# A change to a kernel

A Trainium2 kernel in raw Bass. Each change is traced through the code before it is run; then its result is given, and at the end why.

## The inputs

From the reference program:

~~~python
kernel_name = 'mk_decoder_postln_d4_seqx_r8_ed93b0'
~~~

The reference program's inputs, by name, type and shape:

~~~text
x: float32 [4, 512, 128]
ctx_768: float32 [4, 77, 96]
L0_attn_Wq: float32 [128, 128]
L0_attn_gq: float32 [128]
L0_attn_bq: float32 [128]
L0_attn_Wk: float32 [128, 128]
L0_attn_gk: float32 [128]
L0_attn_bk: float32 [128]
L0_attn_Wv: float32 [128, 128]
L0_attn_gv: float32 [128]
L0_attn_bv: float32 [128]
L0_attn_Wp: float32 [128, 128]
L0_attn_bp: float32 [128]
L0_xattn_Wq: float32 [128, 128]
L0_xattn_bq: float32 [128]
L0_xattn_Wkv: float32 [256, 96]
L0_xattn_bkv: float32 [256]
L0_xattn_Wo: float32 [128, 128]
L0_xattn_bo: float32 [128]
L0_ffn_ln1_weight: float32 [128]
L0_ffn_ln1_bias: float32 [128]
L0_ffn_ln2_weight: float32 [128]
L0_ffn_ln2_bias: float32 [128]
L0_ffn_qkv_weight: float32 [192, 128]
L0_ffn_proj_weight: float32 [128, 128]
L0_ffn_router_weight: float32 [8, 128]
L0_ffn_moe_w1: float32 [8, 128, 256]
L0_ffn_moe_w2: float32 [8, 256, 128]
L1_attn_Win: float32 [128, 128]
L1_attn_b_in: float32 [128]
L1_attn_Wg: float32 [128, 128]
L1_attn_bg: float32 [128]
L1_attn_Wout: float32 [128, 128]
L1_attn_bout: float32 [128]
L1_attn_convw: float32 [128, 3]
L1_attn_convb: float32 [128]
L1_attn_A: float32 [128, 16]
L1_attn_Wb: float32 [128, 16]
L1_attn_bb: float32 [16]
L1_attn_Wc: float32 [128, 16]
L1_attn_bc: float32 [16]
L1_attn_Wdt: float32 [128, 128]
L1_attn_bdt: float32 [128]
L1_xattn_Wq: float32 [128, 128]
L1_xattn_bq: float32 [128]
L1_xattn_Wk: float32 [96, 128]
L1_xattn_bk: float32 [128]
L1_xattn_Wv: float32 [96, 128]
L1_xattn_bv: float32 [128]
L1_xattn_Wo: float32 [128, 128]
L1_xattn_bo: float32 [128]
L1_ffn_ln1_w: float32 [128]
L1_ffn_ln2_w: float32 [128]
L1_ffn_wq: float32 [128, 128]
L1_ffn_wk: float32 [128, 128]
L1_ffn_wv: float32 [128, 128]
L1_ffn_wo: float32 [128, 128]
L1_ffn_gate_w: float32 [8, 128]
L1_ffn_w1: float32 [8, 256, 128]
L1_ffn_w2: float32 [8, 128, 256]
L1_ffn_w3: float32 [8, 256, 128]
L2_attn_w_qkv: float32 [128, 16, 192]
L2_attn_b_qkv: float32 [16, 192]
L2_attn_w_out: float32 [16, 64, 128]
L2_attn_b_out: float32 [128]
L2_xattn_Wq: float32 [128, 512]
L2_xattn_Wk: float32 [96, 512]
L2_xattn_Wv: float32 [96, 512]
L2_xattn_Wout: float32 [512, 128]
L2_xattn_bout: float32 [128]
L2_ffn_g1: float32 [128]
L2_ffn_g2: float32 [128]
L2_ffn_wq: float32 [128, 128]
L2_ffn_wk: float32 [128, 32]
L2_ffn_wv: float32 [128, 32]
L2_ffn_wo: float32 [128, 128]
L2_ffn_gate: float32 [128, 4]
L2_ffn_w1: float32 [4, 128, 384]
L2_ffn_w2: float32 [4, 384, 128]
L2_ffn_w3: float32 [4, 128, 384]
L3_attn_Wq: float32 [128, 128]
L3_attn_Wk: float32 [128, 128]
L3_attn_Wv: float32 [128, 128]
L3_attn_Wr: float32 [128, 128]
L3_xattn_Wq: float32 [128, 1024]
L3_xattn_Wk: float32 [96, 1024]
L3_xattn_Wv: float32 [96, 1024]
L3_xattn_Wo: float32 [1024, 128]
L3_xattn_bo: float32 [128]
L3_xattn_q_down: float32 [128, 32]
L3_xattn_q_up: float32 [32, 1024]
L3_xattn_q_alpha: float32 [1]
L3_xattn_k_down: float32 [96, 32]
L3_xattn_k_up: float32 [32, 1024]
L3_xattn_k_alpha: float32 [1]
L3_xattn_v_down: float32 [96, 32]
L3_xattn_v_up: float32 [32, 1024]
L3_xattn_v_alpha: float32 [1]
L3_xattn_o_down: float32 [1024, 32]
L3_xattn_o_up: float32 [32, 128]
L3_xattn_o_alpha: float32 [1]
L3_xattn_Wk_ipa: float32 [96, 1024]
L3_xattn_Wv_ipa: float32 [96, 1024]
L3_ffn_router_weight: float32 [16, 128]
L3_ffn_e_bias: float32 [16]
L3_ffn_gate_w: float32 [16, 64, 128]
L3_ffn_up_w: float32 [16, 64, 128]
L3_ffn_down_w: float32 [16, 128, 64]
L3_ffn_sh_gate_w: float32 [128, 128]
L3_ffn_sh_up_w: float32 [128, 128]
L3_ffn_sh_down_w: float32 [128, 128]
~~~

## The kernel

This version passes the check below. Parts that the changes do not touch are left out, as marked.

~~~python
import math
from contextlib import ExitStack, contextmanager
from dataclasses import dataclass
import numpy as np
import concourse.bass as bass
from concourse import mybir
F32 = mybir.dt.float32
BF16 = mybir.dt.bfloat16
ALU = mybir.AluOpType
ACT = mybir.ActivationFunctionType
AX = mybir.AxisListType
FIRST, LAST = 0, 12
B, N, D = 4, 512, 128
TOK = B * N
TILES = TOK // 128
QT = N // 128
CTX, CD = 77, 96
IPA = 4
NH = 16
# ... lines 20 to 25 left out
BANK_ST, BANK_PV, BANK_V, BANK_A = 2, 4, 6, 7
RING = {"V": (6, 0, 1, 2), "A": (7, 3, 4, 5)}
# ... lines 28 to 39 left out
def half_turn(w, dh):
    v = w.reshape(w.shape[0], -1, 2, dh // 2)
    return v[:, :, ::-1].reshape(w.shape)
def rope_tables(dh):
# ... lines 44 to 46 left out
    cos, sin = np.zeros((128, N), np.float32), np.zeros((128, N), np.float32)
    for r0 in range(0, 128, dh):
        cos[r0:r0 + dh] = np.cos(ang)
        sin[r0:r0 + dh] = np.sin(ang)
        sin[r0:r0 + dh // 2] = -np.sin(ang[:dh // 2])
    return cos, sin
def repeat_heads(w):
    return np.repeat(w.reshape(128, 4, 8), 4, axis=1).reshape(128, 128)
def slopes():
    start = 2.0 ** (-2.0 ** (-(math.log2(NH) - 3)))
    return [8.0 * start * start ** i for i in range(NH)]
# ... lines 58 to 65 left out
def head_mask():
    of_four = np.kron(np.tile(np.eye(4), (4, 1)), np.ones((8, 1)))
    return np.concatenate([np.kron(np.eye(NH), np.ones((8, 1))), of_four], 1)
def half_mask():
    return np.kron(np.eye(2), np.ones((64, 1)))
def pieces(stage, a):
    g = lambda n: a[f"{stage}_{n}"]
    if stage == "L0_attn":
        return dict(wq=g("Wq").T, wk=g("Wk").T, wv=g("Wv").T, wp=g("Wp").T, bp=row(g("bp")),
                    gam=np.stack([g("gq"), g("gk"), g("gv")], 1), bet=np.stack([g("bq"), g("bk"), g("bv")], 1),
                    blocks=np.kron(np.eye(16), np.ones((8, 8))))
    if stage == "L0_xattn":
        wkv, bkv = g("Wkv").reshape(NH, 2, 8, CD), g("bkv").reshape(NH, 2, 8)
        return dict(wq=g("Wq").T, wk=wkv[:, 0].reshape(128, CD).T,
                    wv=wkv[:, 1].reshape(128, CD).T, wo=g("Wo").T,
                    bq=per_head(g("bq")), bk=per_head(bkv[:, 0]), bv=per_head(bkv[:, 1]),
                    bo=over_rows(g("bo")), heads=head_mask())
    if stage == "L0_ffn":
        qkv = g("qkv_weight")
        k, v = (np.repeat(qkv[128 + 32 * i:160 + 32 * i].reshape(4, 8, 128), 4, axis=0).reshape(128, 128).T for i in (0, 1))
        return dict(n1w=g("ln1_weight").reshape(-1, 1), n1b=g("ln1_bias").reshape(-1, 1),
# ... lines 87 to 89 left out
    if stage == "L1_attn":
        return dict(win=g("Win"), wg=g("Wg"), wout=g("Wout"), wdt=g("Wdt"), wbc=np.concatenate([g("Wb"), g("Wc")], 1), a=g("A"),
                    bin=g("b_in").reshape(-1, 1), bg=g("bg").reshape(-1, 1), convw=g("convw"),
                    convb=g("convb").reshape(-1, 1), bdt=g("bdt").reshape(-1, 1),
                    bb=np.broadcast_to(g("bb"), (128, 16)), bc=np.broadcast_to(g("bc"), (128, 16)), bout=row(g("bout")))
    if stage == "L1_xattn":
        return dict(wq=g("Wq"), wk=g("Wk"), wv=g("Wv"), wo=g("Wo"), bq=per_head(g("bq")), bk=per_head(g("bk")),
                    bv=per_head(g("bv")), bo=over_rows(g("bo")), heads=head_mask())
    if stage == "L1_ffn":
        return dict(n1w=g("ln1_w").reshape(-1, 1), n2w=g("ln2_w").reshape(-1, 1),
                    wq=g("wq").T, wk=g("wk").T, wv=g("wv").T, wo=g("wo").T, router=g("gate_w").T,
                    w1=kv_cols(g("w1").transpose(0, 2, 1), 256), w3=kv_cols(g("w3").transpose(0, 2, 1), 256),
                    w2=rows_tiled(g("w2").transpose(0, 2, 1).reshape(-1, 128)))
    if stage == "L2_attn":
        w, b = g("w_qkv").reshape(128, NH, 3, 64), g("b_qkv").reshape(NH, 3, 64)
        q, k, v = (w[:, :, i].reshape(128, 1024) for i in range(3))
# ... lines 106 to 113 stand in the diff
                    bo=over_rows(g("bout")), heads=half_mask())
    if stage == "L2_ffn":
        cos, sin = rope_tables(8)
        return dict(n1w=g("g1").reshape(-1, 1), n2w=g("g2").reshape(-1, 1),
                    wq=g("wq"), wqt=half_turn(g("wq"), 8), wk=repeat_heads(g("wk")), wkt=repeat_heads(half_turn(g("wk"), 8)),
                    wv=g("wv"), wo=g("wo"),
                    router=g("gate"), w1=kv_cols(g("w1"), 384), w3=kv_cols(g("w3"), 384),
                    w2=rows_tiled(g("w2").reshape(-1, 128)), cos=cos, sin=sin)
    if stage == "L3_attn":
        return dict(wq=g("Wq"), wk=g("Wk"), wvt=g("Wv").T, wr=g("Wr"))
    if stage == "L3_xattn":
        alpha = np.concatenate([np.broadcast_to(g(f"{n}_alpha"), (128, 1)) for n in "qkvo"], 1)
        ups = np.concatenate([g("q_up"), g("k_up"), g("v_up")], 0)
# ... lines 127 to 130 left out
        return dict(wqt=rows_tiled(np.ascontiguousarray(g("Wq").T)), wk=g("Wk"), wki=g("Wk_ipa"), wv=g("Wv"), wvi=g("Wv_ipa"),
# ... lines 132 to 134 left out
    return dict(router=g("router_weight").T, ebias=np.broadcast_to(g("e_bias"), (128, 16)),
# ... lines 136 to 152 left out
    before = np.broadcast_to((np.arange(16)[None, :] < np.arange(16)[:, None]).astype(np.float32).reshape(1, 256), (128, 256))
# ... lines 154 to 170 left out
def phase(k):
# ... lines 172 to 174 left out
    for sem in s.names.values():
# ... lines 176 to 183 left out
def load_weights(k, i):
    if i >= LAST:
        return
    cols = k.wd[i].shape[1]
    k.nc.sync.dma_start(k.W[i % 2][:, 0:cols], k.wd[i]).then_inc(k.w_loaded[i], 16)
def normalise(k, i, src, dst, eps, rms=False, scale=None, shift=None, store=False, prefetch=None):
    nc = k.nc
    w, w_ready = weights(k, i)
    P = k.P
    half = TILES // 2
# ... lines 194 to 196 left out
    with ExitStack() as st, phase(k) as (block, s):
        sb = lambda n, *shape: st.enter_context(nc.sbuf_tensor(f"{n}_{k.serial}", [128, *shape], F32))
# ... lines 199 to 201 left out
        def _(sp):
            if prefetch is not None:
                load_weights(k, prefetch)
            if store:
                sp.wait_ge(s("norm_v"), sum(len(t) for t in on_v))
                sp.wait_ge(s("norm_a"), sum(len(t) for t in on_a))
                sp.dma_start(k.out, dst[:]).then_inc(k.stored, 16)
                sp.wait_ge(k.stored, 16)
        def turned(eng, c):
            eng.wait_ge(s("turned"), c + 1)
            return k.XT[:, N * c:N * (c + 1)], P[:, c, :]
# ... lines 213 to 257 left out
        def _(a):
            if scale is not None and not store:
                w_ready(a)
            for h in range(2):
# ... lines 262 to 267 left out
                for t in on_a[h]:
                    a.activation(dst[:, t, :], src[:, t, :], ACT.Identity, scale=rstd[:, t:t + 1],
                                 bias=0.0 if rms else nmr[:, t:t + 1]).then_inc(s("norm_a"), 1)
# ... lines 271 to 274 left out
        def _(pe):
            if not store:
                for c in range(4):
# ... lines 278 to 281 left out
                    last.then_inc(s("turned"), 1)
class Attention:
# ... lines 284 to 318 left out
    def pe(self, pe, s, b):
        k, H, nk, kp = self.k, self.H, self.nk, self.kp
        P, QA, KA, VA, PT = k.P, k.QA, k.KA, k.VA, k.PT
# ... lines 322 to 324 left out
        bank = {"V": BANK_V, "A": BANK_A}
# ... lines 326 to 349 left out
        sb, tb = [0], [0]
        def scores(h, u):
            pe.wait_ge(s("max_done"), b * H * self.units + sb[0] + 1)
            bk = self.s_banks[sb[0] % self.s_ring]
            sb[0] += 1
            q, kk = self.operand(QA, h, R0), self.operand(KA, h, R0)
            if self.units == 1:
                for t in range(QT):
                    last = pe.matmul(P[:, bk, nk * t:nk * (t + 1)], q[:, 128 * t:128 * (t + 1)], kk[:, 0:nk],
                                     start=True, stop=True)
            else:
                w = 128 * (u + 1) if self.causal else nk
                last = pe.matmul(P[:, bk, 0:w], q[:, 128 * u:128 * (u + 1)], kk[:, 0:w], start=True, stop=not self.causal)
                if self.causal:
                    last = pe.matmul(P[:, bk, w - 128:w], k.identb[:], k.maskq[:], start=False, stop=True)
            last.then_inc(s("score"), 1)
        def transposed(h, t):
            n = b * H * self.kt + tb[0]
            bk = BANK_ST + tb[0] % 2
# ... lines 369 to 394 left out
        def values(h, tiles):
            if tiles[0] == 0:
                pe.wait_ge(s("exp_done"), (b * H + h + 1) * self.kt + 2)
            for g in range(self.ns):
                if tiles[0] == 0 and h % self.pg == 0:
                    pe.wait_ge(s("pv_read"), (b * (H // self.pg) + h // self.pg) * self.ns + g + 1)
                p = 32 * (h % self.pg) if self.narrow else 0
                m = 32 if self.narrow else self.vc
                for t in tiles:
                    w = self.width(t)
                    last = pe.matmul(P[p:p + m, BANK_PV + g, N - w:N], VA[:, t, h // self.vrep, m * g:m * (g + 1)],
                                     PT[:, h % self.slots, t, N - w:N], start=t == 0, stop=t == self.kt - 1)
                if tiles[-1] == self.kt - 1:
                    last.then_inc(s("value"), 1)
# ... lines 409 to 485 left out
    def dve(self, v, s, b):
        k, H = self.k, self.H
        P = k.P
        cnt, own, sb = [0], [0], [0]
# ... lines 490 to 501 left out
        for j in self.jobs:
            if j["ch"] != "V":
                continue
            bk = RING["V"][cnt[0] % len(RING["V"])]
# ... lines 506 to 512 left out
            if kind == "cols":
                v.tensor_scalar(j["dst"], ps, j["bias"], None, ALU.add).then_inc(s("v_free"), 1)
            elif kind == "pair":
                v.tensor_copy(j["dst"][0], P[0:64, bk, 0:j["n"]])
                v.tensor_copy(j["dst"][1], P[64:128, bk, 0:j["n"]]).then_inc(s("v_free"), 1)
            elif kind == "halves":
                v.tensor_scalar(j["dst"][0], ps[0:64, :], j["bias"][0:64, :], None, ALU.add)
                v.tensor_scalar(j["dst"][1], ps[64:128, :], j["bias"][64:128, :], None, ALU.add).then_inc(s("v_free"), 1)
            elif kind == "rows":
                v.tensor_copy(j["dst"], ps.rearrange("p (h d) -> p h d", d=self.dh)).then_inc(s("v_free"), 1)
            elif kind == "split":
                parts, bias = j["dst"], 0.0 if j["bias"] is None else j["bias"]
# ... lines 525 to 528 left out
            elif kind == "rope1":
                v.scalar_tensor_tensor(k.R1, ps, j["bias"], j["tab"], ALU.add, ALU.mult).then_inc(s("v_free"), 1)
            elif kind in ("half1", "half2"):
                r = k.PT[:, j["n_pair"] % 2, 0 if kind == "half1" else 1, :]
                v.scalar_tensor_tensor(r, ps, j["bias"], j["tab"], ALU.add, ALU.mult).then_inc(s("v_free"), 1)
                if kind == "half2":
                    v.wait_ge(s("v_free"), b * self.n_v + cnt[0] + 1)
                    r0 = k.PT[:, j["n_pair"] % 2, 0, :]
                    v.tensor_tensor(r0, r0, r, ALU.add).then_inc(s("roped"), 1)
            else:
                step(v.scalar_tensor_tensor(k.R2, ps, j["bias"], j["tab"], ALU.add, ALU.mult))
                step(v.tensor_tensor(k.R1, k.R1, k.R2, ALU.add))
                split(k.R1, j["dst"])
        def maxima(h, u):
            sb[0] += 1
            v.wait_ge(s("score"), b * H * self.units + sb[0])
            bk = self.s_banks[(sb[0] - 1) % self.s_ring]
# ... lines 546 to 578 left out
        def divide(h):
            dh, vc = self.dh, self.vc
            for u in range(self.tr_units):
# ... lines 582 to 585 left out
                if self.narrow:
                    ps = P[:, tr, :].rearrange("p (t h c) -> p t h c", h=GROUP, c=32)
                    g = h // GROUP
                    v.reciprocal(k.rc[:], ps[:, :, :, dh]).then_inc(s("recip"), 1)
                    v.wait_ge(s("recip"), n + 1)
# ... lines 591 to 596 left out
                if self.ns == 1:
                    r = k.rc[:, 0:nt, 0]
                    v.reciprocal(r, ps[:, :, dh]).then_inc(s("recip"), 1)
                    v.wait_ge(s("recip"), n + 1)
                    v.tensor_tensor(o, ps[:, :, 0:dh], r.unsqueeze(2).to_broadcast([128, nt, dh]), ALU.mult).then_inc(s("norm_done"), 1)
                else:
                    r0, r1 = k.rc[:, 0:nt, 0], k.rc[:, 0:nt, 1]
                    v.reciprocal(r0, ps[:, :, dh])
                    v.reciprocal(r1, ps[:, :, 2 * vc - 1]).then_inc(s("recip"), 1)
                    v.wait_ge(s("recip"), 2 * n + 1)
                    t2 = k.seg2[:, 0:nt, :]
                    v.tensor_tensor(o, ps[:, :, 0:dh], r0.unsqueeze(2).to_broadcast([128, nt, dh]), ALU.mult)
                    v.tensor_tensor(t2, ps[:, :, vc:2 * vc - 1], r1.unsqueeze(2).to_broadcast([128, nt, dh]), ALU.mult).then_inc(s("recip"), 1)
                    v.wait_ge(s("recip"), 2 * n + 2)
# ... lines 611 to 623 left out
        for c in range(self.nf):
            if self.ot_ch[c] == "V":
                full()
                v.tensor_copy(k.OT[:, c, :], P[:, RING["V"][c // 2 % 4], :]).then_inc(s("v_free"), 1)
# ... lines 628 to 637 left out
    def act(self, a, s, b):
        k, H = self.k, self.H
        P = k.P
# ... lines 641 to 644 left out
        for j in self.jobs:
            if j["ch"] == "R":
                n = j["n_pair"]
                a.wait_ge(s("roped"), b * self.n_rope + n + 1)
                a.activation(j["dst"][0], k.PT[0:64, n % 2, 0, :], ACT.Copy)
                a.activation(j["dst"][1], k.PT[64:128, n % 2, 0, :], ACT.Copy).then_inc(s("rope_taken"), 1)
            if j["ch"] != "A":
                continue
            bk = RING["A"][cnt[0] % len(RING["A"])]
            full()
            ps = P[0:j["m"], bk, 0:j["n"]]
            if j["kind"] == "cols":
                a.activation(j["dst"], ps, ACT.Identity, bias=j["bias"]).then_inc(s("a_free"), 1)
            elif j["kind"] == "cast":
                a.activation(j["dst"], ps, ACT.Copy).then_inc(s("a_free"), 1)
            elif j["kind"] == "halves":
                a.activation(j["dst"][0], ps[0:64, :], ACT.Identity, bias=j["bias"][0:64, :])
                a.activation(j["dst"][1], ps[64:128, :], ACT.Identity, bias=j["bias"][64:128, :]).then_inc(s("a_free"), 1)
            elif j["kind"] == "pair":
                a.activation(j["dst"][0], P[0:64, bk, 0:j["n"]], ACT.Copy)
                a.activation(j["dst"][1], P[64:128, bk, 0:j["n"]], ACT.Copy).then_inc(s("a_free"), 1)
            else:
                a.activation(j["dst"], ps.rearrange("p (h d) -> p h d", d=self.dh), ACT.Copy).then_inc(s("a_free"), 1)
        tb = [0]
        def exponentials(h):
            for t in range(self.kt):
                tb[0] += 1
                w = self.width(t)
                a.wait_ge(s("clipped" if self.clip else "score_t"), b * H * self.kt + tb[0] + (2 if self.clip else 0))
                if t == 0:
                    a.wait_ge(s("value"), (b * H + h + 1) * self.ns)
                src = k.C2[0:self.kp, h % 2, :] if self.clip else P[0:self.kp, BANK_ST + (tb[0] - 1) % 2, 0:w]
                a.activation(k.PT[0:self.kp, h % self.slots, t, N - w:N], src, ACT.Exp, scale=self.scale).then_inc(s("exp_done"), 1)
        def copy_out(h):
            m = 128 if self.narrow else self.vc
            for g in range(self.ns):
                a.wait_ge(s("value"), (b * H + h + self.slots) * self.ns + g + 1)
                slot = g if self.ns == 2 else h // self.pg % 2
                a.activation(k.OA[0:m, slot, :], P[0:m, BANK_PV + g, :], ACT.Copy).then_inc(s("pv_read"), 1)
# ... lines 684 to 690 left out
        for c in range(self.nf):
            if self.ot_ch[c] == "A":
                full()
                a.activation(k.OT[:, c, :], P[:, RING["A"][c // 2 % 4], :], ACT.Copy).then_inc(s("a_free"), 1)
# ... lines 695 to 699 left out
    def run(self, i, prefetch=None, once=None, kaug=None):
        k, nc = self.k, self.k.nc
        w, w_ready = weights(k, i)
        ctx = self.nk < 128
        n_consts = self.ns + 1 + (1 if ctx or self.narrow else 0)
        with phase(k) as (block, s):
            @block.sync
            def _(sp):
                if self.narrow:
                    sp.dma_start(k.SEL[:, 0], k.sel_in[0]).then_inc(s("select"), 16)
                    sp.dma_start(k.SEL[:, 1], k.sel_in[1]).then_inc(s("select"), 16)
                if prefetch is not None:
                    load_weights(k, prefetch)
                if kaug is not None:
                    sp.wait_ge(s("keys_zero"), 1)
                    sp.dma_start(k.KA[64:64 + self.aug, 0:self.H, 0:self.nk], kaug).then_inc(s("kaug"), 16)
# ... lines 716 to 733 left out
            def _(v):
                w_ready(v)
                self.dve_start(v, s)
                if ctx:
                    v.memset(k.PT[64:128, :, :, :], 0.0).then_inc(s("zeros"), 1)
# ... lines 739 to 778 left out
def narrow_jobs(k, w, kv, nk, vcols, rope=False):
# ... lines 780 to 792 left out
    for t in range(-(-nk // 128)):
# ... lines 794 to 799 left out
        jobs.append(dict(ch="A", kind="rows", m=kp, n=vcols, mms=mms, dst=k.VA[0:kp, t, 0:vcols // 8, 0:8]))
    for side, dst, parts, n in ((0, k.QA, k.PQ, N), (1, k.KA, k.PK, nk)):
        for p in range(NH // 2):
            d = dst[:, p, 0:n] if side == 0 else (dst[0:64, 2 * p, 0:n], dst[64:128, 2 * p + 1, 0:n])
            jobs.append(dict(ch="A" if side == 0 else "VA"[p % 2], kind="cast" if side == 0 else "halves", m=128, n=n, dst=d, bias=k.max_rows,
                             needs=(side + 1) * (2 if rope else 1),
# ... lines 806 to 809 left out
def attention_buffers(k, narrow, nk, heads, vheads, vc, clip=False, rope=False, segments=False):
    kt = -(-nk // 128)
    with ExitStack() as st:
        k.serial += 1
        def sb(name, shape, dt=F32):
            return st.enter_context(k.nc.sbuf_tensor(f"{name}_{k.serial}", shape, dt))
# ... lines 816 to 819 left out
        k.PT = sb("PT", [128, 4 if narrow and kt == QT else 2, kt, N])
        nf = heads * (8 if narrow else 64) // 128
        k.O = sb("O", [128, QT, nf * 128])
        k.OT = k.PT[:].rearrange("p a t n -> p (a t) n") if nf == 2 * kt else sb("OT", [128, nf, N])
        if narrow:
            k.MB, k.MF = sb("MB", [128, QT, NH // 2, 128], BF16), sb("MF", [128, QT, NH])
            k.SEL = sb("SEL", [128, 2, NH // 2 * 3 * 128], BF16)
            k.PQ, k.PK = sb("PQ", [128, 3, N], BF16), sb("PK", [128, 3, nk], BF16)
            k.R1 = sb("R1", [128, N])[:]
            k.R2 = sb("R2", [128, N])[:] if rope else None
# ... lines 830 to 842 left out
def ffn_attention(k, i, causal, rope, vrep):
    w, _ = weights(k, i)
    vh = NH // vrep
    with attention_buffers(k, True, N, NH, vh, 32, rope=rope):
        Attention(k, NH, 8, N, 8 ** -0.5, causal=causal, vrep=vrep, jobs=narrow_jobs(k, w, "x", N, vh * 8, rope=rope),
                  wo=w["wo"], src=k.X, dst=k.Hs, static=self_static(k)).run(i, prefetch=i + 1)
def l2_attn(k, i):
    nc, P = k.nc, k.P
    w, w_ready = weights(k, i)
    PAIRS = NH // 2
    ITEMS = B * PAIRS
    SC = 192 ** -0.5
    BANK_S, BANK_T, BANK_O, BANK_Y, BANK_P = 0, 2, 4, 6, 7
# ... lines 856 to 865 stand in the diff
            return k.XT[:, N * b:N * (b + 1)] if t is None else k.XT[:, N * b + 128 * t:N * b + 128 * (t + 1)]
        def cols(n):
            g = n % PAIRS
            return slice(128 * g, 128 * (g + 1))
        def piece(n, h, u):
# ... lines 871 to 879 stand in the diff
            for g in range(PAIRS):
                last = pe.matmul(P[:, BANK_Y, 0:128], w["bv"][:, g:g + 1].to_broadcast([128, 128]), w["wo"][:, 128 * g:128 * (g + 1)],
# ... lines 882 to 896 stand in the diff
            def turn(n, j):
                u = QT - 1 - j
                pe.wait_ge(s("shares"), QT * n + j + 1)
                pe.wait_ge(s("t_out"), 2 * (QT * n + j))
                for h in range(2):
                    for t in range(u + 1):
                        last = pe.transpose(P[:, BANK_T + h, 128 * t:128 * (t + 1)], piece(n, h, u)[:, 128 * t:128 * (t + 1)], k.ident[:])
                last.then_inc(s("turned"), 1)
            def scores(n, j):
                u = QT - 1 - j
                pe.wait_ge(s("roped"), 2 * n + 2)
                pe.wait_ge(s("biased"), 2 * (QT * n + j))
                wd = 128 * (u + 1)
                for h in range(2):
                    r = slice(64 * h, 64 * h + 64)
                    last = pe.matmul(P[:, BANK_S + h, 0:wd], QR[r, n % 2, 128 * u:128 * (u + 1)], KR[r, n % 2, 0:wd], start=True, stop=True)
                last.then_inc(s("score"), 1)
            def weighted(n, t):
                if t == 0:
                    pe.wait_ge(s("t_out"), 2 * QT * (n + 1))
                    if n >= 2:
# ... lines 918 to 924 stand in the diff
            def result(n):
                b, g = n // PAIRS, n % PAIRS
                pe.wait_ge(s("o_out"), n + 1)
                if g == 0:
                    pe.wait_ge(s("added"), b) if b else pe.wait_ge(s("const_out"), 1)
                for t in range(QT):
# ... lines 931 to 971 stand in the diff
                v.wait_ge(s("exp"), 2 * (QT * n + j + 1))
                if n >= 2:
                    v.wait_ge(s("shares"), QT * (n - 2) + j + 1)
                v.reciprocal(RC[:, n % 2, u, :], SM[:, n % 2, u, :]).then_inc(s("recip"), 1)
            def add(b):
                v.wait_ge(s("y"), PAIRS * (b + 1))
                if b == 0:
# ... lines 979 to 996 stand in the diff
                u = QT - 1 - j
                a.wait_ge(s("turned"), QT * n + j + 1)
                if n >= 2:
                    a.wait_ge(s("o"), n - 1)
                for h in range(2):
                    a.activation(PT[:, n % 2, h, 0:u + 1, 128 * u:128 * (u + 1)],
                                 P[:, BANK_T + h, 0:128 * (u + 1)].rearrange("p (t q) -> p t q", q=128), ACT.Copy).then_inc(s("t_out"), 1)
            def exponentials(n, j):
                u = QT - 1 - j
                if n >= 2:
                    a.wait_ge(s("recip"), QT * (n - 2) + j + 1)
                for h in range(2):
# ... lines 1009 to 1043 stand in the diff
                for h in range(2):
# ... lines 1045 to 1058 stand in the diff
    with k.nc.sbuf_tensor("al", [128, 4], F32) as al, phase(k) as (block, s):
        @block.tensor
        def _(pe):
            w_ready(pe)
            for c in range(8):
                last = pe.matmul(P[:, c // 4, 128 * (c % 4):128 * (c % 4 + 1)], w["ups"][0:RANK, 128 * c:128 * (c + 1)], w["downs"][0:RANK, :],
                                 start=True, stop=True)
                if c % 4 == 3:
                    last.then_inc(s("product"), 1)
            for n in (1, 2):
                r = slice(RANK * n, RANK * (n + 1))
                for u in range(2):
                    pe.matmul(P[0:CD, 2 * n + u, :], w["downs"][r, 0:CD], w["ups"][r, 512 * u:512 * (u + 1)],
                              start=True, stop=True).then_inc(s("product"), 1)
# ... lines 1073 to 1078 left out
        def _(v):
            w_ready(v)
            v.tensor_scalar(al[:], w["alpha"], 1.0 / RANK, None, ALU.mult).then_inc(s("al"), 1)
            v.wait_ge(s("al"), 1)
            for n in range(8):
                name, rows = (("wqt", 128), ("wk", CD), ("wv", CD), ("wo", 128))[n // 2]
# ... lines 1085 to 1108 left out
def context_attention(k, i, c):
    nc, P = k.nc, k.P
    w, w_ready = weights(k, i)
    U, UB, H, SC = c.units, c.in_batch, c.heads, c.dh ** -0.5
# ... lines 1113 to 1134 left out
    with ExitStack() as st, phase(k) as (block, s):
        sb = lambda n, *sh: st.enter_context(nc.sbuf_tensor(f"x{n}_{k.serial}", [128, *sh], F32))
        ED = 3 if c.narrow else 2
        E, PT, VP = sb("e", ED, 16, CTX), sb("pt", 2, 10, 128), sb("vp", 2, 10, 128)
        PN = E if c.narrow else sb("pn", ED, 16 * CTX)
        MX, SM, RC = (sb(n, 2, len(c.segs), 16) for n in ("mx", "sm", "rc"))
# ... lines 1141 to 1150 left out
        def turned(e, n):
            t, a, rows, _ = chunks[n]
            if c.narrow:
                return e.rearrange("p h j -> p (h j)")[:, a:a + rows]
            at = 64 * (H * t + 2 * a) if rows == 128 else 1024 + LEFT * (H * t + a)
            return e[:, at:at + rows]
# ... lines 1157 to 1162 left out
        def _(pe):
            w_ready(pe)
            for n, o in enumerate(outs):
                kind, p = o[0], int(o[1:] or 0)
                cols = slice(128 * p, 128 * (p + 1))
# ... lines 1168 to 1170 left out
                if len(c.segs) == 1:
                    pe.matmul(dst, w["w" + kind][:, cols], k.CT[:, 0, :], start=True, stop=True).then_inc(s("prep"), 1)
                else:
                    pe.matmul(dst, w["w" + kind][:, cols], k.CT[:, 1, :], start=True, stop=False)
                    pe.matmul(dst, w["w" + kind + "i"][:, cols], k.CT[:, 2, :], start=False, stop=True).then_inc(s("prep"), 1)
            pe.wait_ge(s("prep_a"), len(outs) // 2)
            pe.wait_ge(s("prep_v"), len(outs) // 2)
            def keys(b):
                if at[f"keys {b}"]:
                    pe.wait_ge(s("t_free"), at[f"keys {b}"])
                if c.narrow:
                    pe.matmul(P[:, 4, :], w["wq"], k.XT[:, N * b:N * (b + 1)], start=True, stop=True).then_inc(s("t_full"), 1)
# ... lines 1183 to 1189 left out
            def values(b):
                pe.wait_ge(s("t_free"), at[f"values {b}"])
                pe.wait_ge(s("built_v"), b + 1)
                for n in range(folded):
                    bk, cols = bank(n)
                    r = rows_of[n]
                    if c.narrow:
                        mms = [(VB[:, b % 2].rearrange("p h j -> p (h j)")[:, 128 * n:128 * n + r], w["wo"])]
                    elif n < c.pairs:
                        mms = [(VM[:, b % 2, n, :], w["wo"][:, 128 * n:128 * (n + 1)])]
                    else:
                        h0, hs = left[n - c.pairs]
                        mms = [(VL[:, b % 2, H * LEFT * p + LEFT * h0:H * LEFT * p + LEFT * (h0 + hs)], w["wo"][:, 128 * p:128 * (p + 1)])
                               for p in range(h0 // 2, (h0 + hs + 1) // 2)]
                    for m, (l, r_) in enumerate(mms):
                        last = pe.matmul(P[0:r, bk, cols], l, r_, start=m == 0, stop=m == len(mms) - 1)
                last.then_inc(s("t_full"), 1)
            def scores(n):
                b = n // UB
                if n % UB == 0:
                    pe.wait_ge(s("t_free"), at[f"keys {b}"] + 1)
                    if c.narrow:
                        pe.wait_ge(s("built_k"), b + 1)
                for f in range(2):
                    if n:
                        pe.wait_ge(s("sub"), 2 * (n - 1) + f + 1)
                    for m in (2 * f, 2 * f + 1):
                        t, h0 = n * c.per + 4 * m // H, 4 * m % H
                        if c.narrow:
                            rows = slice(32 * m, 32 * m + 32)
                            l = QB[rows, b % 2, 128 * (t % QT):128 * (t % QT + 1)]
                            r = KB[rows, b % 2]
                        else:
                            l, r = k.XT[:, 128 * t:128 * (t + 1)], KP[:, b % 2, CTX * h0:CTX * (h0 + 4)]
                        last = pe.matmul(P[:, m, 0:4 * CTX], l, r, start=True, stop=True)
                    last.then_inc(s("s_full"), 1)
            def turn(n):
                pe.wait_ge(s("t_free"), at[f"turn {n}"])
                pe.wait_ge(s("shares"), n + 1)
                for m, ch in enumerate(chunks):
                    bk, cols = bank(m)
                    last = pe.transpose(P[0:ch[2], bk, cols], turned(PN[:, n % ED], m), k.ident[:])
                last.then_inc(s("t_full"), 1)
            def result(n):
                pe.wait_ge(s("t_free"), at[f"turn {n}"] + 1)
                if n % UB == 0:
                    pe.wait_ge(s("t_free"), at[f"values {n // UB}"] + 1)
                if n:
                    pe.wait_ge(s("added"), n)
                for t in range(c.per):
                    mine = [m for m, ch in enumerate(chunks) if ch[0] == t]
                    for m in mine:
                        r = chunks[m][2]
                        last = pe.matmul(P[:, 7, 128 * t:128 * (t + 1)], PT[0:r, n % 2, m, :], VP[0:r, n // UB % 2, chunks[m][3], :],
                                         start=m == mine[0], stop=m == mine[-1])
                last.then_inc(s("y"), 1)
# ... lines 1246 to 1265 left out
        def _(a):
            w_ready(a)
            for n, o in enumerate(outs):
                if n % 2 == 0:
                    d, src, bias = prepared(a, n, o)
                    if bias is None:
                        a.activation(d, src, ACT.Copy).then_inc(s("prep_a"), 1)
                    else:
                        a.activation(d, src, ACT.Identity, bias=bias).then_inc(s("prep_a"), 1)
            def keys(b):
# ... lines 1276 to 1278 left out
                if c.narrow:
                    a.activation(QB[:, b % 2, :], P[:, 4, :], ACT.Identity, bias=w["bq"]).then_inc(s("t_free"), 1)
                elif H == 16:
                    a.activation(KP[:, b % 2, 0:12 * CTX].rearrange("p (u j) -> p u j", u=2), P[:, 4:6, 0:6 * CTX], ACT.Copy)
                    a.activation(KP[:, b % 2, 12 * CTX:], P[:, 6, 0:4 * CTX], ACT.Copy).then_inc(s("t_free"), 1)
                else:
                    a.activation(KP[:, b % 2, :].rearrange("p (u j) -> p u j", u=2), P[:, 4:6, 0:4 * CTX], ACT.Copy).then_inc(s("t_free"), 1)
# ... lines 1286 to 1289 left out
            def values(b):
                a.wait_ge(s("t_full"), at[f"values {b}"] + 1)
                if b >= 2:
                    a.wait_ge(s("y"), UB * (b - 1))
                whole = [n for n in range(folded) if rows_of[n] == 128]
                last = out_of(VP[:, b % 2], whole, 128)
                for n in range(len(whole), folded):
                    last = out_of(VP[:, b % 2], [n], rows_of[n])
                last.then_inc(s("t_free"), 1)
            def turn(n):
                a.wait_ge(s("t_full"), at[f"turn {n}"] + 1)
                if n >= 2:
                    a.wait_ge(s("y"), n - 1)
                last = out_of(PT[:, n % 2], full, 128)
                if len({chunks[m][2] for m in part}) == 1:
                    last = out_of(PT[:, n % 2], part, chunks[part[0]][2])
                else:
                    for m in part:
                        last = out_of(PT[:, n % 2], [m], chunks[m][2])
                last.then_inc(s("t_free"), 1)
            def exponentials(n):
                for f in range(2):
                    a.wait_ge(s("sub"), 2 * n + f + 1)
                    e = E[:, n % ED, 8 * f:8 * f + 8, :].rearrange("p h j -> p (h j)")
                    a.activation(e, e, ACT.Exp, scale=SC).then_inc(s("exp"), 1)
# ... lines 1315 to 1327 left out
        def _(v):
            w_ready(v)
            for n, o in enumerate(outs):
                if n % 2 == 1:
                    d, src, bias = prepared(v, n, o)
                    if bias is None:
                        v.tensor_copy(d, src).then_inc(s("prep_v"), 1)
                    else:
                        v.tensor_scalar(d, src, bias, None, ALU.add).then_inc(s("prep_v"), 1)
            nm, ns = [0], [0]
            def maximum(n, f):
# ... lines 1339 to 1341 left out
                if c.narrow and n >= ED:
                    v.wait_ge(s("t_full"), at[f"turn {n - ED}"] + 1)
                elif n >= ED:
                    v.wait_ge(s("shares"), n - ED + 1)
# ... lines 1346 to 1364 left out
            def add(n):
                v.wait_ge(s("y"), n + 1)
                if n == 0:
                    v.wait_ge(s("biased"), 1)
                x = k.X[:, c.per * n:c.per * (n + 1), :].rearrange("p t d -> p (t d)")
                v.tensor_tensor(x, x, P[:, 7, 0:128 * c.per], ALU.add).then_inc(s("added"), 1)
            for n in range(U + LAG_X):
                if 0 <= n - LAG_X < U:
                    add(n - LAG_X)
                if n < U:
# ... lines 1375 to 1379 left out
                    if n >= 2:
                        v.wait_ge(s("shares"), n - 1)
                    v.reciprocal(RC[:, n % 2], SM[:, n % 2]).then_inc(s("recip"), 1)
        @block.gpsimd
        def _(g):
# ... lines 1385 to 1403 left out
            def build_values(b):
# ... lines 1405 to 1411 left out
                for f in range(2):
                    half = w["heads"][:, f:f + 1]
# ... lines 1414 to 1416 left out
            def shares(n):
                g.wait_ge(s("recip"), n + 1)
                over = lambda m, n_: RC[:, n % 2, m].unsqueeze(2).to_broadcast([128, 16, n_])
                e = E[:, n % ED]
                if c.narrow:
                    g.tensor_tensor(e, e, over(0, CTX), ALU.mult).then_inc(s("shares"), 1)
                    return
                if n >= ED:
                    g.wait_ge(s("t_full"), at[f"turn {n - ED}"] + 1)
                p = PN[:, n % ED]
                g.tensor_tensor(p[:, 0:1024].rearrange("p (h j) -> p h j", j=64), e[:, :, 0:64], over(0, 64), ALU.mult)
                rest = p[:, 1024:].rearrange("p (h j) -> p h j", j=LEFT)
                for m, (k0, k1) in enumerate(c.segs):
                    k0 = max(k0, 64)
                    last = g.tensor_tensor(rest[:, :, k0 - 64:k1 - 64], e[:, :, k0:k1], over(m, k1 - k0), ALU.mult)
                last.then_inc(s("shares"), 1)
# ... lines 1433 to 1445 left out
def l0_attn(k, i):
    nc, P = k.nc, k.P
    w, w_ready = weights(k, i)
    with ExitStack() as st, phase(k) as (block, s):
        sb = lambda n, sh: st.enter_context(nc.sbuf_tensor(n, sh, F32))
        S = [sb(f"l0_{n}", [128, TOK]) for n in "qkv"]
# ... lines 1452 to 1525 left out
        def _(a):
            for j in range(3):
# ... lines 1528 to 1530 left out
                for c in range(4):
                    a.activation(S[j][:, N * c:N * (c + 1)], P[:, bank0[j] + c, :], ACT.Sigmoid, scale=col[:, j, 3:4],
                                 bias=col[:, j, 5:6]).then_inc(s("sig"), 1)
def l0_ffn_attention(k, i):
    nc, P = k.nc, k.P
    w, w_ready = weights(k, i)
    pairs = [(q, t) for q in range(B) for t in range(q + 1)]
    first = [q * (q + 1) // 2 for q in range(B + 1)]
    with ExitStack() as st, phase(k) as (block, s):
        sb = lambda n, sh: st.enter_context(nc.sbuf_tensor(n, sh, F32))
        QKV = sb("f_qkv", [128, 2, B, 384])
        PR, SC, RD = sb("f_pr", [128, len(pairs), 128]), sb("f_sc", [128, len(pairs), NH]), sb("f_rd", [128, B, NH])
        MX, O, OT = sb("f_mx", [128, B, NH]), sb("f_o", [128, 2, B, 128]), sb("f_ot", [128, 2, N])
# ... lines 1544 to 1630 left out
def l1_attn(k, i):
    nc, P = k.nc, k.P
    w, w_ready = weights(k, i)
    NS = 16
    with ExitStack() as st, phase(k) as (block, s):
        sb = lambda n, sh: st.enter_context(nc.sbuf_tensor(n, sh, F32))
        XC, C1, C2, XS = sb("m_xc", [128, N + 2]), sb("m_c1", [128, N]), sb("m_c2", [128, N]), sb("m_xs", [128, N])
        AB, RE, DT, DTX, Z = (sb(f"m_{n}", [128, N]) for n in ("ab", "re", "dt", "dtx", "z"))
        DA, BX, H, HC = (sb(f"m_{n}", [128, 2, N]) for n in ("da", "bxx", "h", "hc"))
# ... lines 1640 to 1768 left out
def l3_attn(k, i):
    nc, P = k.nc, k.P
    w, w_ready = weights(k, i)
    SC = 128 ** -0.5
    with ExitStack() as st, phase(k) as (block, s):
        sb = lambda n, sh: st.enter_context(nc.sbuf_tensor(n, sh, F32))
        PK, E, WT = (sb(f"a_{n}", [128, B, QT, 128]) for n in ("pk", "e", "wt"))
        MX, SM, GQ, GK, WR, WM = sb("a_mx", [128, 2, B, QT]), sb("a_sm", [128, 2, B, QT]), sb("a_gq", [128, B, 128]), \
# ... lines 1777 to 1840 left out
                    v.tensor_tensor(WT[:, b, :, :], WT[:, b, :, :], E[:, b, :, :], ALU.mult).then_inc(s("weighted"), 1)
# ... lines 1842 to 1847 left out
                v.tensor_tensor(WM[:, b, :], P[:, b, 256:384], w["wq"], ALU.add).then_inc(s("wm"), 1)
# ... lines 1849 to 1852 left out
def route(k, i, E, mode):
    nc, P = k.nc, k.P
    w, w_ready = weights(k, i)
    with ExitStack() as st, phase(k) as (block, s):
        sb = lambda n, sh: st.enter_context(nc.sbuf_tensor(n, sh, F32))
# ... lines 1858 to 1931 left out
def experts(k, i, units, gated, func, hidden_in=None):
    nc, P = k.nc, k.P
    w, w_ready = weights(k, i)
# ... lines 1935 to 1939 left out
        sb = lambda n, sh: st.enter_context(nc.sbuf_tensor(f"{n}_{k.serial}", sh, F32))
# ... lines 1941 to 2042 left out
    nc, P = k.nc, k.P
# ... lines 2044 to 2077 left out
    k.nc, k.x_in, k.const_in, k.ctx_in, k.alibi, k.wd, k.where, k.out, k.serial = nc, x, const, ctx, alibi, wd, where, out, 0
    sb = lambda n, sh, dt=F32: nc.alloc_sbuf_tensor(n, sh, dt)
# ... lines 2080 to 2083 left out
    k.ident, k.before = k.cst[:, 0:128], k.cst[:, 384:640].rearrange("p (i j) -> p i j", j=16)
# ... lines 2085 to 2087 left out
    k.P = nc.alloc_psum_tensor("P", [128, 8, 512], F32)
# ... lines 2089 to 2148 left out
def kernel(**inputs):
# ... lines 2150 to 2169 left out
    alibi = d["alibi"].rearrange("p (h k) -> p h k", k=N)
# ... lines 2171 to 2174 left out
~~~

## The check

Each version is built for the chip and then run in the instruction-level simulator with its race detector on. The run must end, and the outputs must be finite and agree with the reference within bounds. A version can fail by a data race, a semaphore race, a deadlock, NaN or inf, wrong values, a read of memory that it has not written, or a refusal by the build. The simulator fills memory that was never written with NaN and refuses most reads of bytes that still belong to an earlier tile. The race detector takes semaphore waits and drains, with what follows from them, as order. Queue order serves between TensorE's matmuls and transposes, except in the row-tile case below; on another engine it does not order a compute instruction's write after an earlier compute instruction's read, whatever the distance. It also counts as data races, when nothing orders them, two engines on one PSUM bank and 32-partition quadrant, reads included; two matmuls from different row tiles of one tiling mode into one bank and quadrant; and two Pool instructions in which different Q7 cores both read or both write the same 16 partitions, the cores being counted from each operand's start partition. A wait on an engine's compute instruction covers its earlier compute instructions. Most reads of SBUF or PSUM bytes last written under another tensor's name are refused, padding included.

## Change 1, to the kernel above

~~~diff
--- before.py
+++ after.py
@@ -106,8 +106,8 @@
         bq, bk, bv = (b[:, i].reshape(1, 1024) for i in range(3))
         cos, sin = rope_tables(64)
         cols = lambda r: r.reshape(8, 128).T
-        return dict(wq=q, wqt=half_turn(q, 64), wk=k, wkt=half_turn(k, 64), wv=v,
-                    bq=cols(bq), bqt=cols(half_turn(bq, 64)), bk=cols(bk), bkt=cols(half_turn(bk, 64)), bv=cols(bv),
+        return dict(wq=q, wk=k, wv=v,
+                    bq=cols(bq), bk=cols(bk), bv=cols(bv),
                     wo=rows_tiled(g("w_out").reshape(1024, 128)), bo=over_rows(g("b_out")), cos=cos, sin=sin)
     if stage == "L2_xattn":
         return dict(wqt=rows_tiled(np.ascontiguousarray(g("Wq").T)), wk=g("Wk"), wv=g("Wv"), wo=rows_tiled(g("Wout")),
@@ -856,10 +856,11 @@
     start = [0, 128, 384, 768, 1280]
     with ExitStack() as st, phase(k) as (block, s):
         sb = lambda n, *sh: st.enter_context(nc.sbuf_tensor(f"d_{n}", [128, *sh], F32))
-        BT = sb("bt", NH, N)
+        BT = sb("bt", 4, 2, N)
         E, PT = sb("e", 2, 2, 1280), sb("pt", 2, 2, QT, N)
-        QR, KR, HALF = sb("qr", 2, N), sb("kr", 2, N), sb("half", 2, 2, N)
-        VP, OT = sb("vp", 4, QT, 128), sb("ot", 2, N)
+        QR, KR, RAW, MOVED = sb("qr", 2, N), sb("kr", 2, N), sb("raw", 2, 2, N), sb("moved", 2, 2, N)
+        BY_COS, BY_SIN = sb("by_cos", 2, 2, N), sb("by_sin", 2, N)
+        VP, OT = sb("vp", 3, QT, 128), sb("ot", 2, N)
         MN, SM, RC, CO = sb("mn", 2, QT, 2), sb("sm", 2, QT, 2), sb("rc", 2, QT, 2), sb("co", 128)
         def of_batch(n, t=None):
             b = n // PAIRS
@@ -871,9 +872,23 @@
             return E[:, n % 2, h, start[u]:start[u + 1]]
         @block.sync
         def _(sp):
-            for g in range(PAIRS):
-                sp.dma_start(BT[:, 2 * g:2 * g + 2, :], k.alibi[:, 2 * g:2 * g + 2, :]).then_inc(s(f"bias_{g}"), 16)
+            def distance(n):
+                if n >= 4:
+                    sp.wait_ge(s("biased"), 2 * QT * (n - 3))
+                g = n % PAIRS
+                sp.dma_start(BT[:, n % 4, :, :], k.alibi[:, 2 * g:2 * g + 2, :]).then_inc(s(f"bias_{n % 4}"), 16)
+            for n in range(4):
+                distance(n)
             load_weights(k, i + 1)
+            for n in range(ITEMS):
+                if 4 <= n + 1 < ITEMS:
+                    distance(n + 1)
+                for m in range(2):
+                    sp.wait_ge(s("raw"), 2 * n + m + 1)
+                    if n >= 2:
+                        sp.wait_ge(s("by_sin"), 2 * (n - 2) + m + 1)
+                    for r in range(4):
+                        sp.dma_start(MOVED[32 * r:32 * r + 32, n % 2, m, :], RAW[32 * (r ^ 1):32 * (r ^ 1) + 32, n % 2, m, :]).then_inc(s(f"moved_{n % 2}{m}"), 16)
         @block.tensor
         def _(pe):
             w_ready(pe)
@@ -882,15 +897,19 @@
                                  start=g == 0, stop=g == PAIRS - 1)
             last.then_inc(s("const"), 1)
             def projected(n, m):
-                if m == 1:
-                    pe.wait_ge(s("v_out"), n + 1)
-                elif 4 * n + m:
-                    pe.wait_ge(s("half"), 4 * n + m)
                 if m == 0 and n:
-                    pe.wait_ge(s("v_out"), n)
-                pe.matmul(P[:, BANK_P, :], w[("wq", "wqt", "wk", "wkt")[m]][:, cols(n)], of_batch(n), start=True, stop=True).then_inc(s("proj"), 1)
+                    pe.wait_ge(s("by_cos"), 2 * n)
+                    pe.wait_ge(s("raw"), 2 * n)
+                elif m == 1 and n >= 2:
+                    pe.wait_ge(s("v_out"), n - 1)
+                elif m == 1:
+                    pe.wait_ge(s("by_cos"), 2 * n + 1)
+                    pe.wait_ge(s("raw"), 2 * n + 1)
+                pe.matmul(P[:, BANK_P, :], w[("wq", "wk")[m]][:, cols(n)], of_batch(n), start=True, stop=True).then_inc(s("proj"), 1)
             def values(n):
-                pe.wait_ge(s("half"), 4 * n + 1)
+                q = min(2 * (n + 2) + 1, 2 * ITEMS)
+                pe.wait_ge(s("by_cos"), q)
+                pe.wait_ge(s("raw"), q)
                 for t in range(QT):
                     last = pe.matmul(P[:, BANK_P, 128 * t:128 * (t + 1)], of_batch(n, t), w["wv"][:, cols(n)], start=True, stop=True)
                 last.then_inc(s("v"), 1)
@@ -918,7 +937,7 @@
                         pe.wait_ge(s("o_out"), n - 1)
                 for h in range(2):
                     r = slice(64 * h, 64 * h + 64)
-                    last = pe.matmul(P[r, BANK_O + n % 2, 128 * t:N], VP[:, n % 4, t, r], PT[:, n % 2, h, t, 128 * t:N],
+                    last = pe.matmul(P[r, BANK_O + n % 2, 128 * t:N], VP[:, n % 3, t, r], PT[:, n % 2, h, t, 128 * t:N],
                                      start=t == 0, stop=t == QT - 1)
                 if t == QT - 1:
                     last.then_inc(s("o"), 1)
@@ -931,41 +950,46 @@
                     last = pe.matmul(P[:, BANK_Y, 128 * t:128 * (t + 1)], OT[:, n % 2, 128 * t:128 * (t + 1)], w["wo"][:, 128 * g:128 * (g + 1)],
                                      start=g == 0 and t == 0, stop=g == PAIRS - 1 and t == QT - 1)
                 last.then_inc(s("y"), 1)
-            for n in range(ITEMS + 4):
+            for n in range(ITEMS + 5):
                 for j in range(QT):
-                    if n < ITEMS:
-                        projected(n, j)
+                    if j % 2 == 0 and n < ITEMS:
+                        projected(n, j // 2)
+                    if 0 <= n - 3 < ITEMS:
+                        turn(n - 3, j)
                     if 0 <= n - 2 < ITEMS:
-                        turn(n - 2, j)
-                    if 0 <= n - 1 < ITEMS:
-                        scores(n - 1, j)
-                    if j == 0 and n < ITEMS:
-                        values(n)
-                    if j == 1 and 0 <= n - 4 < ITEMS:
-                        result(n - 4)
-                    if 0 <= n - 3 < ITEMS:
-                        weighted(n - 3, j)
+                        scores(n - 2, j)
+                    if j == 1 and 0 <= n - 2 < ITEMS:
+                        values(n - 2)
+                    if j == 1 and 0 <= n - 5 < ITEMS:
+                        result(n - 5)
+                    if 0 <= n - 4 < ITEMS:
+                        weighted(n - 4, j)
         @block.vector
         def _(v):
             w_ready(v)
             v.wait_ge(s("const"), 1)
             v.tensor_tensor(CO[:], P[:, BANK_Y, 0:128], w["bo"], ALU.add).then_inc(s("const_out"), 1)
-            def rope(n, m):
-                v.wait_ge(s("proj"), 4 * n + m + 1)
+            def by_cos(n, m):
+                v.wait_ge(s("proj"), 2 * n + m + 1)
+                if n >= 2:
+                    v.wait_ge(s("roped"), 2 * (n - 2) + m + 1)
+                v.scalar_tensor_tensor(BY_COS[:, n % 2, m, :], P[:, BANK_P, :], w[("bq", "bk")[m]][:, n % PAIRS:n % PAIRS + 1], w["cos"],
+                                       ALU.add, ALU.mult).then_inc(s("by_cos"), 1)
+            def by_sin(n, m):
+                v.wait_ge(s(f"moved_{n % 2}{m}"), 64 * (n // 2 + 1))
                 if n:
-                    v.wait_ge(s("roped"), 2 * (n - 1) + m // 2 + 1)
-                bias = w[("bq", "bqt", "bk", "bkt")[m]][:, n % PAIRS:n % PAIRS + 1]
-                v.scalar_tensor_tensor(HALF[:, m // 2, m % 2, :], P[:, BANK_P, :], bias, w[("cos", "sin")[m % 2]], ALU.add, ALU.mult).then_inc(s("half"), 1)
+                    v.wait_ge(s("roped"), 2 * (n - 1) + m + 1)
+                v.tensor_tensor(BY_SIN[:, m, :], MOVED[:, n % 2, m, :], w["sin"], ALU.mult).then_inc(s("by_sin"), 1)
             def biased(n, j):
                 u = QT - 1 - j
                 v.wait_ge(s("score"), QT * n + j + 1)
-                if n < PAIRS and j == 0:
-                    v.wait_ge(s(f"bias_{n}"), 16)
+                if j == 0:
+                    v.wait_ge(s(f"bias_{n % 4}"), 16 * (n // 4 + 1))
                 if n >= 2:
                     v.wait_ge(s("turned"), QT * (n - 2) + j + 1)
                 wd = 128 * (u + 1)
                 for h in range(2):
-                    v.tensor_tensor_reduce(piece(n, h, u), P[:, BANK_S + h, 0:wd], BT[:, 2 * (n % PAIRS) + h, N - wd:N], -SC, 3e38,
+                    v.tensor_tensor_reduce(piece(n, h, u), P[:, BANK_S + h, 0:wd], BT[:, n % 4, h, N - wd:N], -SC, 3e38,
                                            ALU.add, ALU.min, MN[:, n % 2, u, h:h + 1]).then_inc(s("biased"), 1)
             def recip(n, j):
                 u = QT - 1 - j
@@ -979,18 +1003,20 @@
                     v.wait_ge(s("offset"), 1)
                 x = k.X[:, QT * b:QT * (b + 1), :].rearrange("p t d -> p (t d)")
                 v.tensor_tensor(x, x, P[:, BANK_Y, :], ALU.add).then_inc(s("added"), 1)
-            for n in range(ITEMS + 5):
+            for n in range(ITEMS + 6):
                 for j in range(QT):
-                    if n < ITEMS:
-                        rope(n, j)
-                    if 0 <= n - 1 < ITEMS:
-                        biased(n - 1, j)
-                    if j >= 1 and 0 <= n - 1 < ITEMS:
-                        recip(n - 1, j - 1)
-                    if j == 0 and 0 <= n - 2 < ITEMS:
-                        recip(n - 2, QT - 1)
-                    if j == 2 and n >= 4 and (n - 4) % PAIRS == PAIRS - 1 and n - 4 < ITEMS:
-                        add((n - 4) // PAIRS)
+                    if j % 2 == 0 and n < ITEMS:
+                        by_cos(n, j // 2)
+                    if j % 2 == 0 and 0 <= n - 1 < ITEMS:
+                        by_sin(n - 1, j // 2)
+                    if 0 <= n - 2 < ITEMS:
+                        biased(n - 2, j)
+                    if j >= 1 and 0 <= n - 2 < ITEMS:
+                        recip(n - 2, j - 1)
+                    if j == 0 and 0 <= n - 3 < ITEMS:
+                        recip(n - 3, QT - 1)
+                    if j == 2 and n >= 5 and (n - 5) % PAIRS == PAIRS - 1 and n - 5 < ITEMS:
+                        add((n - 5) // PAIRS)
         @block.scalar
         def _(a):
             def turned(n, j):
@@ -1009,35 +1035,43 @@
                     a.wait_ge(s("biased"), 2 * (QT * n + j) + h + 1)
                     a.activation(piece(n, h, u), piece(n, h, u), ACT.Exp, scale=-1.0, bias=MN[:, n % 2, u, h:h + 1],
                                  accum_out=SM[:, n % 2, u, h:h + 1]).then_inc(s("exp"), 1)
+            def raw(n, m):
+                a.wait_ge(s("proj"), 2 * n + m + 1)
+                if n >= 2:
+                    a.wait_ge(s(f"moved_{n % 2}{m}"), 64 * (n // 2))
+                a.activation(RAW[:, n % 2, m, :], P[:, BANK_P, :], ACT.Identity, bias=w[("bq", "bk")[m]][:, n % PAIRS:n % PAIRS + 1]).then_inc(s("raw"), 1)
             def values(n):
                 a.wait_ge(s("v"), n + 1)
-                if n >= 4:
-                    a.wait_ge(s("o"), n - 3)
-                a.activation(VP[:, n % 4, :, :].rearrange("p t d -> p (t d)"), P[:, BANK_P, :], ACT.Copy).then_inc(s("v_out"), 1)
+                if n >= 3:
+                    a.wait_ge(s("o"), n - 2)
+                a.activation(VP[:, n % 3, :, :].rearrange("p t d -> p (t d)"), P[:, BANK_P, :], ACT.Copy).then_inc(s("v_out"), 1)
             def outputs(n):
                 a.wait_ge(s("o"), n + 1)
                 if n >= 2:
                     a.wait_ge(s("y"), n - 1)
                 a.activation(OT[:, n % 2, :], P[:, BANK_O + n % 2, :], ACT.Copy).then_inc(s("o_out"), 1)
-            for n in range(ITEMS + 5):
+            w_ready(a)
+            for n in range(ITEMS + 6):
                 for j in range(QT):
-                    if j == 0 and 0 <= n - 4 < ITEMS:
-                        outputs(n - 4)
+                    if j % 2 == 0 and n < ITEMS:
+                        raw(n, j // 2)
+                    if j == 0 and 0 <= n - 5 < ITEMS:
+                        outputs(n - 5)
+                    if 0 <= n - 3 < ITEMS:
+                        turned(n - 3, j)
                     if 0 <= n - 2 < ITEMS:
-                        turned(n - 2, j)
-                    if 0 <= n - 1 < ITEMS:
-                        exponentials(n - 1, j)
-                    if j == 0 and n < ITEMS:
-                        values(n)
+                        exponentials(n - 2, j)
+                    if j == 1 and 0 <= n - 2 < ITEMS:
+                        values(n - 2)
         @block.gpsimd
         def _(g):
             g.wait_ge(s("const_out"), 1)
             g.tensor_tensor(k.X[:], k.X[:], CO[:].unsqueeze(1).to_broadcast([128, TILES, D]), ALU.add).then_inc(s("offset"), 1)
             def rope(n, m):
-                g.wait_ge(s("half"), 4 * n + 2 * m + 2)
+                g.wait_ge(s("by_sin"), 2 * n + m + 1)
                 if n >= 2:
                     g.wait_ge(s("score"), QT * (n - 1))
-                g.tensor_tensor((QR, KR)[m][:, n % 2, :], HALF[:, m, 0, :], HALF[:, m, 1, :], ALU.add).then_inc(s("roped"), 1)
+                g.tensor_tensor((QR, KR)[m][:, n % 2, :], BY_COS[:, n % 2, m, :], BY_SIN[:, m, :], ALU.add).then_inc(s("roped"), 1)
             def shares(n, j):
                 u = QT - 1 - j
                 g.wait_ge(s("recip"), QT * n + j + 1)
@@ -1045,14 +1079,14 @@
                     e = piece(n, h, u)
                     last = g.tensor_tensor(e, e, RC[:, n % 2, u, h:h + 1].to_broadcast([128, 128 * (u + 1)]), ALU.mult)
                 last.then_inc(s("shares"), 1)
-            for n in range(ITEMS + 2):
+            for n in range(ITEMS + 3):
                 for j in range(QT):
-                    if j >= 1 and 0 <= n - 1 < ITEMS:
-                        shares(n - 1, j - 1)
-                    if j == 0 and 0 <= n - 2 < ITEMS:
-                        shares(n - 2, QT - 1)
-                    if j % 2 == 1 and n < ITEMS:
-                        rope(n, j // 2)
+                    if j >= 1 and 0 <= n - 2 < ITEMS:
+                        shares(n - 2, j - 1)
+                    if j == 0 and 0 <= n - 3 < ITEMS:
+                        shares(n - 3, QT - 1)
+                    if j % 2 == 1 and 0 <= n - 1 < ITEMS:
+                        rope(n - 1, j // 2)
 def merge_low_rank(k, i):
     w, w_ready = weights(k, i)
     P = k.P
~~~

### Trace

1. The hunks, in order.
- `pieces`, L2_attn: drops `wqt`, `wkt`, `bqt`, `bkt`.
- Buffers: `BT` shrinks to [4,2,N]; `HALF` gives way to `RAW`, `MOVED`, `BY_COS` [2,2,N] and `BY_SIN` [2,N]; `VP` has 3 slots.
- Sync: `distance(n)` streams the bias into `BT[n % 4]` on `bias_0..3`; four DMAs per (n, m) copy `RAW` to `MOVED` with 32-partition groups swapped, on `moved_{n % 2}{m}`.
- TensorE `projected`, `values`: two projections per item into `BANK_P` (7), waits on `by_cos`, `raw`, `v_out`.
- `weighted`: `VP[n % 3]`.
- TensorE loop: new lags. VectorE: `by_cos`, `by_sin` replace `rope`; `biased` reads `BT[n % 4]`.
- VectorE loop: new lags.
- ScalarE: new `raw` reading `BANK_P`, `w_ready(a)`, `values` on 3 slots, new lags.
- GpSimd: `rope` adds `BY_COS` and `BY_SIN`; new lags.

2. Removed names. The printed l2_attn uses `wq`, `wk`, `wv`, `wo`, `bq`, `bk`, `bv`, `bo`, `cos`, `sin`, all still packed. With `cols = lambda r: r.reshape(8, 128).T`, column g holds the bias of pair g, and `n % PAIRS` selects it.

3. Space per partition, N = 512 fp32 = 2 KiB. Before: BT 32, QR+KR 8, HALF 8, VP 8 KiB = 56 KiB. After: BT 16, QR+KR 8, RAW 8, MOVED 8, BY_COS 8, BY_SIN 4, VP 6 = 58 KiB. Growth is 2 KiB; the global allocations are in left-out lines, so no total can be formed.

4. Values of the rotation. `half_turn(w, 64)` swaps the two 32-column halves of each head. In the projected layout those columns are partitions, so `r ^ 1` swaps 0-31 with 32-63 and 64-95 with 96-127: the same permutation. `RAW` holds projection plus bias, so `MOVED` equals the old `wqt` product plus `bqt`. `BY_SIN = MOVED * sin` matches the old `HALF[:, m, 1]`. All SBUF inputs of `by_sin` start at partition 0.

5. Readers of `BANK_P` after a projection. ITEMS = 32. `projected(0, 0)` has no wait (n = 0, m = 0) and raises `proj` to 1.
- VectorE `by_cos(0, 0)`: `v.wait_ge(s("proj"), 2 * n + m + 1)`, value 1; the `roped` wait is skipped for n < 2. It reads `P[:, BANK_P, :]`, all 128 partitions.
- ScalarE `raw(0, 0)`: `a.wait_ge(s("proj"), 2 * n + m + 1)`, value 1; the `moved` wait is skipped for n < 2. It reads `P[:, BANK_P, :]`, all 128 partitions.

Question: does anything order these two reads? Before `raw(0, 0)` ScalarE executes only `w_ready(a)` and the `proj` wait. Before `by_cos(0, 0)` VectorE executes `w_ready(v)`, the `const` wait, the `CO` add on bank 6 and the `proj` wait. ScalarE never waits on `by_cos`. VectorE never waits on `raw`; its first path to `raw` outside TensorE runs through `moved` in `by_sin`, which first comes at iteration 1, after `by_cos(0, 0)`.

6. Is there an order through TensorE? `proj` = 1 comes from a matmul issued before either read, and TensorE waits on `by_cos` and `raw` only before the next projection. That orders both reads before the next write, not against each other. The old code had one reader per fill of bank 7: `rope` on VectorE after a projection, `values` on ScalarE after the V matmuls. The check counts two engines on one PSUM bank and quadrant as a race, reads included, and the Trainium skill, PSUM — Partial Sum Buffer, states that a ScalarE read with a VectorE read on one bank and quadrant raises the collision error. The pair at n = 0, m = 0 is unordered on every schedule, in all four quadrants. The same holds at a middle trip: at n = 10, m = 0 both wait `proj` ≥ 21, with extra waits `roped` ≥ 17 and `moved_00` ≥ 320, both about item 8.

7. Writers of `BANK_P`. TensorE order in iteration n: `projected(n,0)`, `values(n-2)`, `projected(n,1)`.
- `projected(0,1)` waits `by_cos`, `raw` ≥ 1; `projected(1,0)` ≥ 2; `projected(1,1)` ≥ 3; `projected(2,0)` ≥ 4.
- `values(0)` at iteration 2: q = 5, the readers of `projected(2,0)`. `projected(2,1)` waits `v_out` ≥ 1, raised by ScalarE `values(0)`.
- Tail: `values(30)` and `values(31)` both have q = min(65 or 67, 64) = 64. `values(31)` overwrites the bank that ScalarE `values(30)` reads, with no `projected` between to wait on `v_out`. Before it, TensorE `turn(30, 1)` at iteration 33 waits `t_out` ≥ 2·(120+1) = 242, raised by ScalarE `turned(30, 0)` at iteration 33, later on ScalarE than `values(30)` at iteration 32. A wait on a compute instruction covers earlier compute instructions of that engine, so this closes.

8. `RAW` and `MOVED`. Sync waits `raw` ≥ 2n+m+1 before copying, and each (n, m) adds 4·16 = 64. `by_sin(0,0)` waits `moved_00` ≥ 64, `by_sin(2,0)` ≥ 128. `raw(2,0)` waits `moved_00` ≥ 64 before rewriting slot 0. Sync at n = 2 waits `by_sin` ≥ m+1, which itself followed the 64 wait, so increments to 128 come after that VectorE wait; they also follow `raw` ≥ 5, hence ScalarE's wait at 64. Only whole batches are waited for.

9. `BT` ring. `distance(4)` waits `biased` ≥ 8, the end of item 0, before refilling slot 0; `biased(4,0)` waits `bias_0` ≥ 32. It is issued at sync n = 3, before the moves of item 3. `biased(0,*)` runs at VectorE iteration 2 and needs `by_sin(1,*)` from sync n = 1; no cycle arises. The last, `distance(31)`, waits 2·4·28 = 224 ≤ 256.

10. `BY_COS`, `BY_SIN`, `VP`. `by_cos(2,0)` waits `roped` ≥ 1, the GpSimd read of slot 0. `by_sin(1,0)` waits `roped` ≥ 1, the read of `BY_SIN[:, 0]`. GpSimd `rope` waits only on `by_sin`, and `by_cos(n,m)` precedes `by_sin(n,m)` on VectorE by one iteration, so the wait covers it. ScalarE `values(3)` at iteration 5, j = 1 waits `o` ≥ 1, raised by `weighted(0,3)` at TensorE iteration 4.

11. Deadlock probe. `scores(0,0)` at iteration 2 needs `roped` ≥ 2: GpSimd iteration 1, j = 3, fed by `by_sin(0,1)` at VectorE iteration 1, j = 2. `turn(0,0)` at iteration 3 needs `shares` ≥ 1 from iteration 2, j = 1. Each points to an earlier slot.

12. Weighing. Arithmetic, rings and semaphore counts close in steps 4 and 7 to 11. The open fault is steps 5 and 6: `by_cos(0,0)` on VectorE and `raw(0,0)` on ScalarE read bank 7 released by the same `proj` ≥ 1, with no wait between them. It occurs at the first item of l2_attn on every schedule. A space refusal from 2 KiB growth is possible but unsupported by the printed lines. The forecast is a PSUM bank conflict reported as a data race.

Verdict before the run: it fails with a data race (chance of passing: 3 in 100).

### Result

The version failed with a data race.

~~~text
PsumBankConflict: PSUM bank conflict (core 0): Activation READ(P) and the earlier DVE READ(P) both use PSUM bank 7, partitions 0-31, and nothing orders them: the earlier instruction is DVE instruction #1971 and engine Activation is only synchronized with DVE instructions through #1969.
Prior Instruction I-10964 : DVE TensorScalarPtr wait:S[count12]>=1 out=[dt.float32@d_by_cos_set:[[2048, 128], [1, 512]]] in=[dt.float32@P_set+3584:[[4096, 128], [1, 512]], dt.float32@W0_set+3072:[[8582, 128], [1, 1]], dt.float32@W0_set+4248:[[8582, 128], [1, 512]]] op0=AluOpType.add reverse0=False op1=AluOpType.mult reverse1=False apply_transpose=False is_tensor_scalar_addr=False is_scalar_tensor_tensor=True is_tensor_tensor_scan=False negate_second_output=False  update:S[count13]++1
Current Instruction I-12266 : ACT Activation wait:S[count12]>=1 out=[dt.float32@d_raw_set:[[2048, 128], [1, 512]]] in=[dt.float32@P_set+3584:[[4096, 128], [1, 512]], dt.float32@W0_set+3072:[[8582, 128], [1, 1]], 1, 0] func=ActivationFunctionType.Identity  update:S[count4]++1
~~~

## Trying a fix

Steps 5 and 6 found this fault. The DVE prior is `by_cos(0, 0)` and the Activation current is `raw(0, 0)`: both wait count12 ≥ 1 (`proj`) and read bank 7. `raw` needs a wait on its own `by_cos`, for every item.

~~~diff
--- before.py
+++ after.py
@@ -1038,4 +1038,5 @@
             def raw(n, m):
                 a.wait_ge(s("proj"), 2 * n + m + 1)
+                a.wait_ge(s("by_cos"), 2 * n + m + 1)
                 if n >= 2:
                     a.wait_ge(s(f"moved_{n % 2}{m}"), 64 * (n // 2))
~~~

Each `raw(n, m)` now follows `by_cos(n, m)`, so bank 7 has one reader at a time. The risk is a cycle: `by_cos(n, 1)` follows `recip(n-2, 0)`, which needs `exponentials(n-2, 0)`, issued at j = 0 before `raw(n, 1)` at j = 2; `by_cos(n, 0)` needs only ScalarE work of iteration n-1. The next `by_cos` follows a projection that waits on `raw`, so the count is safe. Space is unchanged; a hidden second fault remains possible. Chance of passing: 88 in 100.

The patched version passed the check.

The run confirms the one added wait in `raw`; the patched version was not run on a chip. It cures the fault and gives up the overlap of the two reads, which the bank forbids; the change stays whole. The forecast's "The next `by_cos` follows a projection that waits on `raw`" is false for m = 1, n ≥ 2: `projected` waits on `v_out` there, and `values(n - 2)` before it waits on `raw`. The count stays safe.

## Why change 1 failed

Two engines must not access one PSUM bank and quadrant unordered, reads included; the check states it, and the Trainium skill, PSUM — Partial Sum Buffer, agrees. The kernel before the change had one reader per fill of bank 7: `rope` after a projection, ScalarE `values` after the V matmuls. By that page the fault is real on a chip too: ScalarE and VectorE reads that overlap on one bank and quadrant raise the collision error and mostly return wrong data.

The trace in hindsight. Steps 5 and 6 decided it. Step 3 could form no total because the global allocations are left out; the version built and ran, so the space doubt is settled. Step 7 raised a second suspicion, `values(31)` against ScalarE `values(30)`, and closed it through `t_out` ≥ 242; the patched version adds no wait in `values` and passes, which agrees with that closure in the simulator. Step 10's "GpSimd `rope` waits only on `by_sin`" is false for n ≥ 2, where `rope` also waits on `score` before it rewrites its slot of `QR` or `KR`; the step's point that the `by_sin` wait covers `by_cos` holds. The middle-trip pair at n = 10 was not reported on its own, as the message names the first pair; the added wait covers it as well.

To carry over. When a change lets a second engine read or write a PSUM bank and quadrant that another engine uses, check that waits order the two accesses, directly or through other engines; a shared wait on the matmul's semaphore does not order two readers against each other. A wait in one reader on the other's own count supplies the order, once the loops are traced to show that it closes no cycle.
